# Four attention stages with layer normalisation, then a feed-forward block

A Trainium2 kernel in raw Bass, and a series of changes to it. Each change is traced through the code, then its result is given.

Four attention stages and a feed-forward block run over eight batches, with every matmul operand split into a high and a low part and products of the parts summed. Each stage's work is listed in `timetable` by slot, and `body_steps` folds the events of the preceding and following batch into one list of T slots, sorted by slot and then by position in `STEPS`. The tensor engine forms scores, transposes, weighted values and projections in PSUM, while the scalar, vector and pool engines evacuate, normalise and restack them, and the sync engine moves tiles to and from DRAM. `Tally` and `RingTally` turn a count of events into the semaphore value to await, and `turns` extends that count over a hardware loop. Buffers such as `psJ`, `psV`, `OG` and `OT` are reused, each under a semaphore raised by its last reader.

## The inputs

The reference program's inputs, by name, type and shape:

~~~text
x: float32 [8, 512, 512]
ctx_1024: float32 [8, 512, 512]
fside_Bx1xSxS2_0: float32 [8, 1, 512, 512]
mask_Bx1x1xS2_ik0: int32 [8, 1, 1, 512]
mask_1x1xSxS_ik0: int32 [1, 1, 512, 512]
L0_xattn_w_q: float32 [512, 1024]
L0_xattn_w_k: float32 [512, 1024]
L0_xattn_w_v: float32 [512, 1024]
L0_xattn_w_o: float32 [1024, 512]
L0_xattn_ln_g: float32 [512]
L0_xattn_ln_b: float32 [512]
L1_xattn_sa_wq: float32 [512, 512]
L1_xattn_sa_bq: float32 [512]
L1_xattn_sa_wk: float32 [512, 512]
L1_xattn_sa_bk: float32 [512]
L1_xattn_sa_wv: float32 [512, 512]
L1_xattn_sa_bv: float32 [512]
L1_xattn_sa_wo: float32 [512, 512]
L1_xattn_sa_bo: float32 [512]
L1_xattn_ca_wq: float32 [512, 512]
L1_xattn_ca_bq: float32 [512]
L1_xattn_ca_wk: float32 [512, 512]
L1_xattn_ca_bk: float32 [512]
L1_xattn_ca_wv: float32 [512, 512]
L1_xattn_ca_bv: float32 [512]
L1_xattn_ca_wo: float32 [512, 512]
L1_xattn_ca_bo: float32 [512]
L1_xattn_ff_w1: float32 [2048, 512]
L1_xattn_ff_b1: float32 [2048]
L1_xattn_ff_w2: float32 [512, 2048]
L1_xattn_ff_b2: float32 [512]
L1_xattn_ln1_g: float32 [512]
L1_xattn_ln1_b: float32 [512]
L1_xattn_ln2_g: float32 [512]
L1_xattn_ln2_b: float32 [512]
L1_xattn_ln3_g: float32 [512]
L1_xattn_ln3_b: float32 [512]
~~~

## The kernel

This version passes the check below. Parts that the changes do not touch are left out, as marked.

~~~python
from contextlib import ExitStack, contextmanager
B, S, D, FF = 8, 512, 512, 2048
P = 128
NT = S // P
KT = D // P
NF = FF // P
AD = 512
NG = AD // P
COL = {"SA": 0, "CA": 12, "FF": 24, "ZERO": 40}
NCOL = 40
CONSTS = 4
ROW = {"L0": 0, "SA": 1, "CA": 2, "FF": 3}
class Stage:
    def __init__(self, name, dk, block, src, res, dst, context, bias, norm, eps, rows, cols):
        self.name, self.dk, self.block = name, dk, block
        self.src, self.res, self.dst = src, res, dst
        self.context, self.bias, self.norm, self.eps = context, bias, norm, eps
        self.rows, self.cols = rows, cols
        self.heads = AD // dk
        self.per_group = P // dk
        self.steps = self.heads * NT
        self.scale = float(dk) ** -0.5
STAGES = [
    Stage("L0a", 64, 0, "x", "x", "half", True, "side", False, 0.0, None, "ZERO"),
    Stage("L0b", 64, 4, "x", "half", "x1", True, "side", True, 1e-6, "L0", "ZERO"),
    Stage("SA", 32, 8, "x1", "x1", "x2", False, "mask", True, 1e-5, "SA", "SA"),
    Stage("CA", 32, 12, "x2", "x2", "x3", True, None, True, 1e-5, "CA", "CA"),
]
FF_BLOCK, FF_EPS = 16, 1e-5
STEPS = [
    "PROB",
    "P_LO",
    "X_LO",
    "J_LO",
    "P_HI",
    "EXP",
    "SCORE",
    "X_TURN",
    "SIDE",
    "MAX",
    "PV",
    "HEAD_LO",
    "X_HI",
    "HEAD_SUM",
    "GROUP_HI",
    "GROUP_LO",
    "J_HI",
    "C_HI",
    "C_LO",
    "STACK",
    "RES",
    "OUT_SUM",
    "STATS",
    "VAR",
    "NORM",
    "ROWMASK",
    "JOB",
    "TURN",
    "LOAD_X", "LOAD_C", "LOAD_MASK", "LOAD_SIDE", "LOAD_RES",
    "STORE",
]
def timetable(st):
    T, NH = st.steps, st.heads
    wide = st.dk == 64
    ev = []
    def add(slot, step, what=0):
        ev.append((slot, step, what))
    def job(name, slots, later=0):
        for part, slot in enumerate(slots):
            add(slot, "JOB", (name, part))
        if name[0] != "OUT":
            add(slots[-1] + 1 + later, "J_HI", name)
            add(slots[-1] + 2 + later, "J_LO", name)
    for s in range(T):
        add(s, "SCORE", s)
        add(s, "MAX", s)
        add(s + 1, "EXP", s)
        add(s + 2, "PROB", s)
        add(s + 3, "TURN", s)
        add(s + 4, "P_HI", s)
        add(s + 5, "P_LO", s)
    for h in range(NH):
        for kt in range(NT):
            add(NT * h + (9, 9, 10, 10)[kt], "PV", (h, kt))
        add(NT * h + 11, "HEAD_LO", h)
        add(NT * h + 11, "HEAD_SUM", h)
        if h % st.per_group == st.per_group - 1:
            add(NT * h + 12, "GROUP_HI", h // st.per_group)
            add(NT * h + 13, "GROUP_LO", h // st.per_group)
        for piece in range(3):
            first = (-4, -3, -2) if wide else (-3, -2, -2)
            add(NT * h + (first[piece] if h % st.per_group == 0 else piece - 5), "STACK", (h, piece))
    span = T // NG
    for g in range(NG):
        at = span * (g - 1) + (0 if wide else 8)
        job(("Q", g), [at, at, at + 1, at + 1])
        k_at = at + (1 if wide else 2)
        job(("K", g), [k_at, k_at, k_at + 1, k_at + 1])
    if wide:
        job(("V", 0, 0), [-4, -4, -3, -3])
        job(("V", 0, 1), [-2, -2, -1, -1])
        job(("V", 1, 0), [4, 4, 5, 5], 1)
        job(("V", 1, 1), [6, 6, 7, 7])
    else:
        job(("V", 0, 0), [0, 1, 2, 3])
        job(("V", 0, 1), [4, 5, 6, 7])
        job(("V", 1, 0), [28, 29, 30, 31])
        job(("V", 1, 1), [32, 33, 34, 35])
    for tt in range(NT):
        x_at = -12 + tt if wide else -18 + tt + 2 * (tt // 2)
        add(x_at, "X_TURN", tt)
        add(x_at, "X_HI", tt)
        add(x_at + 1, "X_LO", tt)
        add(x_at - 6 if tt < 2 else x_at - (1 if wide else 3), "LOAD_X", tt)
        if st.context:
            c_at = x_at + (tt // 2 if wide else 1)
            add(c_at, "C_HI", tt)
            add(c_at + 1, "C_LO", tt)
            add(c_at - 7 if tt < 2 else c_at - 2, "LOAD_C", tt)
        step = 1 if wide else 2
        out = T + (11 + tt if wide else 12 + 3 * tt)
        job(("OUT", tt), [out] * 4 if wide else [out, out, out + 1, out + 1])
        add(T + 4 + tt, "LOAD_RES", tt)
        add(T + 8 + tt, "RES", tt)
        add(out + step, "OUT_SUM", tt)
        if st.norm:
            add(out + step + 1, "STATS", tt)
            add(out + step + 2, "VAR", tt)
        add(out + step + (4 if wide else 5), "NORM", tt)
        add(out + step + (5 if wide else 6), "STORE", tt)
        if st.bias == "side":
            add(tt - 4, "LOAD_SIDE", tt)
            add(tt - 1, "SIDE", tt)
    if st.bias == "side":
        add(-10, "LOAD_MASK")
        add(-6, "ROWMASK")
    return sorted(ev, key=lambda e: (e[0], STEPS.index(e[1])))
def body_steps(st, prev, nxt):
    T = st.steps
    ev = []
    for slot, step, what in timetable(st):
        off = -1 if slot >= T else 1 if slot < 0 else 0
        if off == 0 or (prev if off < 0 else nxt):
            ev.append((slot % T, STEPS.index(step), step, what, off))
    return [e[2:] for e in sorted(ev, key=lambda e: (e[0], e[1], e[4]))]
def prologue(st):
    return [(step, what, 0) for slot, step, what in timetable(st) if slot < 0]
def drain(st):
    return [(step, what, 0) for slot, step, what in timetable(st) if slot >= st.steps]
class Tally:
    def __init__(self, sem, unit=1, credit=0):
        self.sem, self.unit, self.credit = sem, unit, credit
        self.n, self.per, self.turn, self.marks = 0, 0, None, {}
    def next(self):
        self.n += 1
        return self.n - 1
    def mark(self, name):
        self.marks[name] = self.n - 1
    def marked(self, name):
        return self.marks.get(name)
    def done(self, n):
        v = self.unit * (n + 1) + self.credit
        return v if self.turn is None else self.turn * (self.per * self.unit) + v
class RingTally(Tally):
    def __init__(self, sems, unit=16, credit=0):
        Tally.__init__(self, None, unit, credit)
        self.sems = sems
    def slot(self, n):
        return n % len(self.sems)
    def sem_of(self, n):
        return self.sems[n % len(self.sems)]
    def done(self, n):
        R = len(self.sems)
        v = self.unit * (n // R + 1) + self.credit
        return v if self.turn is None else self.turn * (self.per // R * self.unit) + v
@contextmanager
def turns(eng, count, tallies):
    first = [t.n for t, _ in tallies]
    with eng.Fori(0, count) as r:
        for t, per in tallies:
            t.per, t.turn = per, r
        yield r
    for (t, per), n in zip(tallies, first):
        assert t.n - n == per, (t.sem, t.n - n, per)
        t.turn = None
        t.n += per * (count - 1)
        t.marks = {k: v + per * (count - 1) for k, v in t.marks.items()}
def build(nc, x, ctx_t, side, key_mask, pair_mask, w, rows, cols, out):
# ... lines 189 to 191 left out
    ALU, ACT = mybir.AluOpType, mybir.ActivationFunctionType
    BIG = 3.0e38
    FILL = 1.0e30
    dram = {"x": x, "out": out}
    for name in ("half", "x1", "x2", "x3"):
        dram[name] = nc.dram_tensor(name, (B, S, D), F32, kind="Internal").ap()
    with ExitStack() as stack:
        def sb(name, shape, dt=F32):
            return stack.enter_context(nc.sbuf_tensor(name, shape, dt))
        def sem(name):
            return stack.enter_context(nc.semaphore(name))
        W = sb("W", [P, 8, KT, D], F32R)
        R = sb("R", [P, 8, KT, D], F32R)
        cT = R[:, 0:2]
        VAL = R[:, 2:4].rearrange("p a k n -> p (a k n)").rearrange("p (k n) -> p k n", k=NT)
        PT = [R[:, 4 + 2 * i:6 + 2 * i] for i in range(2)]
        xT = sb("xT", [P, 2, KT, S], F32R)
        RAW = sb("RAW", [P, 4, D])
        xs, cs = RAW[:, 0:2], RAW[:, 2:4]
        QK = sb("QK", [P, 4, S], F32R)
        QS = sb("QS", [P, 2, 3, S], F32R)
        PR = sb("PR", [P, 4, S])
        FB = sb("FB", [P, NT, S])
        OT = sb("OT", [P, 2, NG, S], F32R)
        OG = sb("OG", [P, S])
        Y = sb("Y", [P, NT, D])
        ROWS = sb("ROWS", [P, 3, D])
        COLS = sb("COLS", [P, NCOL + NG])
        MN = sb("MN", [P, 8])
        SM = sb("SM", [P, 8])
        RS = sb("RS", [P, 8])
        ID = sb("ID", [P, P])
        ST = sb("ST", [P, NT, 6])
        MV = sb("MV", [P, NT, 2])
        VE = sb("VE", [P, NT])
        RD = sb("RD", [P, NT])
        CONST = sb("CONST", [P, 3])
        EPS = {1e-6: 1, 1e-5: 2}
        HF = PR
        HH, HL = QK[:, :], QS.rearrange("p r c n -> p (r c) n")[:, 0:4]
        psS = stack.enter_context(nc.psum_tensor("psS", [P, 2, 512], F32))
        psT = stack.enter_context(nc.psum_tensor("psT", [P, 3, 512], F32))
        psJ = stack.enter_context(nc.psum_tensor("psJ", [P, 2, 512], F32))
        psV = stack.enter_context(nc.psum_tensor("psV", [P, 512], F32))
# ... lines 236 to 287 left out
        def w_part(b, part):
            return (W if b < 4 else R)[:, 2 * (b % 4) + part]
        def f32(ap):
            return ap.bitcast(F32)
        def counts(st):
            T, H = st.steps, st.heads
            return dict(xs=NT, x_hi=NT, cs=KT, cs_hi=KT, cs_lo=KT, s=T, s_full=T, exp=T, recip=T, p=T, t=T, t_hi=T,
                        pv=H, pv_half=H, pv_evac=H, o_hi=NG, o_lo=NG, j=2 * NG + 3 * NT, j_own=2 * NG + 3 * NT,
                        j_hi=2 * NG + NT, stack=H, pieces=3 * H, mask=1, mask_ready=1, side=NT, side_ready=NT, res=NT, y=NT, mv=NT,
                        var=NT, rstd=NT, y_norm=NT, gain=NT, y_done=NT, y_sum=NT)
        def turned(st, k):
            return psT[:, 1 if k == st.steps - 1 else k % 3]
        def bias_col(st, which, g):
            return COL[st.cols] + (0 if st.cols == "ZERO" else "QKV".index(which) * NG) + g
        def value_part(st, name, part):
            half, pair, n = name[1], name[2], st.heads // 2
            v = VAL[:, 2 * pair:2 * pair + 2].rearrange("p t (h c) -> p t h c", c=2 * st.dk)
            return v[:, :, half * n:(half + 1) * n, part * st.dk:(part + 1) * st.dk]
        def projected(st, n):
            return psJ[:, n % 2].rearrange("p (t h c) -> p t h c", t=2, c=st.dk)
        def new_stage(tal, st):
            for t in tal.values():
                t.marks.clear()
# ... lines 311 to 324 left out
        def _(sp):
# ... lines 326 to 329 left out
            for tt in range(NT):
                sp.sem_inc(y_stored[tt], 16)
            sp.dma_start(COLS[:, 0:NCOL], cols).then_inc(rows_full, 16)
            def load_x(src, b, tt):
                n = tal["x_hi"].next()
                sp.wait_ge(x_hi, tal["x_hi"].done(n - 2))
                i = tal["xs"].next()
                sp.dma_start(xs[:, tal["xs"].slot(i)], dram[src][b, tt * P:(tt + 1) * P, :]).then_inc(
                    tal["xs"].sem_of(i), 16)
            def load_w(src):
                n = tal["w_lo"].next()
                sp.wait_ge(w_lo, tal["w_lo"].done(n - 4))
                i = tal["ws"].next()
                sp.dma_start(RAW[:, tal["ws"].slot(i)], src).then_inc(tal["ws"].sem_of(i), 16)
            def load_c(st, b, tt):
                n = tal["cs_lo"].next()
                sp.wait_ge(cs_lo, tal["cs_lo"].done(n - 2))
                i = tal["cs"].next()
                sp.dma_start(cs[:, tal["cs"].slot(i)], ctx_t[b, tt * P:(tt + 1) * P, :]).then_inc(
                    tal["cs"].sem_of(i), 16)
            def load_res(res, b, tt):
                i = tal["y"].next()
                sp.wait_ge(y_stored[tt], tal["y"].done(i - NT))
                sp.dma_start(Y[:, tt], dram[res][b, tt * P:(tt + 1) * P, :]).then_inc(y_full[tt], 16)
            def store(name, norm, b, tt):
                which, ready = ("y_done", y_done) if norm else ("y_norm", y_norm)
                n = tal[which].next()
                sp.wait_ge(ready, tal[which].done(n))
                sp.dma_start(dram[name][b, tt * P:(tt + 1) * P, :], Y[:, tt]).then_inc(y_stored[tt], 16)
            def begin(rows, bias_row, blocks):
                for b in blocks:
                    for kt in range(KT):
                        load_w(w[b, kt * P:(kt + 1) * P, :])
                if tal["y"].n:
                    for tt in range(NT):
                        sp.wait_ge(y_stored[tt], tal["y"].done(tal["y"].n - NT + tt))
                if rows is not None:
                    for k in range(0 if bias_row else 1, 3):
                        sp.dma_start(ROWS[:, k], rows_d(rows, k)).then_inc(rows_full, 16)
                sp.wait_ge(w_lo, tal["w_lo"].done(tal["w_lo"].n - 1))
            def rows_d(name, k):
                return rows[ROW[name], k:k + 1, :].to_broadcast([P, D])
            for st in STAGES:
                new_stage(tal, st)
                begin(st.rows, st.cols != "ZERO", range(st.block, st.block + 4))
                if st.bias == "mask":
                    for qt in range(NT):
                        i = tal["side"].next()
                        sp.dma_start(FB[:, qt].bitcast(I32), pair_mask[0, 0, qt * P:(qt + 1) * P, :]).then_inc(
                            tal["side"].sem_of(i), 16)
                def run(steps, batch):
                    for step, k, off in steps:
                        b = batch + off
# ... lines 383 to 392 left out
                        elif step == "LOAD_MASK":
                            last = tal["side_ready"].marked(NT - 1)
                            if last is not None:
                                sp.wait_ge(side_ready, tal["side_ready"].done(last))
                            sp.dma_start(ROWS[:, 0].bitcast(I32), key_mask[b, 0, 0:1, :].to_broadcast([P, S])).then_inc(
                                mask_full, 16)
                        elif step == "LOAD_SIDE":
                            i = tal["side"].next()
                            last = tal["s"].marked(st.steps - NT + k)
                            if last is not None:
                                sp.wait_ge(s_evac, tal["s"].done(last))
                            sp.dma_start(FB[:, k], side[b, 0, k * P:(k + 1) * P, :]).then_inc(tal["side"].sem_of(i), 16)
                        elif step == "LOAD_RES":
                            load_res(st.res, b, k)
                        elif step == "STORE":
                            store(st.dst, st.norm, b, k)
                stage_loop(sp, tal, st, ["xs", "x_hi", "s", "y"] +
                           ([] if st.norm else ["y_norm"]), run)
                if st.norm:
                    tal["y_norm"].n += B * NT
            begin("FF", True, range(FF_BLOCK, FF_BLOCK + 8))
            def ff_inputs(b):
                for tt in range(NT):
                    load_x("x3", b, tt)
            def ff_residuals(b):
                for tt in range(NT):
                    load_res("x3", b, tt)
            def ff_stores(b):
                for tt in range(NT):
                    store("out", True, b, tt)
            ff_inputs(0)
            with turns(sp, B - 1, [(tal[k], NT) for k in ("xs", "x_hi", "y", "y_done")]) as r:
                ff_residuals(r)
                ff_inputs(r + 1)
                ff_stores(r)
            ff_residuals(B - 1)
            ff_stores(B - 1)
            for tt in range(NT):
                sp.wait_ge(y_stored[tt], tal["y"].done(tal["y"].n - NT + tt))
        @block.tensor
        def _(pe):
            tal = dict(xs=RingTally(xs_full), w_lo=Tally(w_lo, credit=4), cs_lo=Tally(cs_lo, credit=2), s=Tally(s_evac, credit=2),
                       p=Tally(p_ready), t=Tally(t_evac, credit=2), pv=Tally(pv_evac, credit=1),
                       o_lo=Tally(o_lo, credit=1), j=Tally(j_evac, credit=2), stack=Tally(stacked, unit=3))
            pe.sem_inc(h_used, 4)
            pe.wait_ge(ident_ready, 1)
            def three(dst, a, b, first=True, last=True):
                nc.tensor.matmul(dst, a[0], b[0], start=first, stop=False)
                nc.tensor.matmul(dst, a[0], b[1], start=False, stop=False)
                return nc.tensor.matmul(dst, a[1], b[0], start=False, stop=last)
            def parts(t, kt, cols):
                return [t[:, p, kt, cols] for p in range(2)]
            def w_parts(b, kt, cols):
                return [w_part(b, p)[:, kt, cols] for p in range(2)]
            def x_turn(tt, psum=psT, ring="t", evac=t_evac, full=t_full):
                i = tal["xs"].next()
                n = tal[ring].next()
                pe.wait_ge(tal["xs"].sem_of(i), tal["xs"].done(i))
                pe.wait_ge(evac, tal[ring].done(n - 2))
                for kt in range(KT):
                    mm = nc.tensor.transpose(psum[:, n % 2, kt * P:(kt + 1) * P],
                                             xs[:, tal["xs"].slot(i), kt * P:(kt + 1) * P], ID[:, :])
                mm.then_inc(full, 1)
            def weights(count):
                for _ in range(count):
                    n = tal["w_lo"].next()
                pe.wait_ge(w_lo, tal["w_lo"].done(n))
            for st in STAGES:
# ... lines 461 to 493 left out
                def values(h, kt):
                    if kt == 0:
                        n = tal["pv"].next()
                        pe.wait_ge(t_evac, tal["t"].done(tal["t"].marked(("turned", NT * h + NT - 1))))
                        pe.wait_ge(pv_evac, tal["pv"].done(n - 1))
                    if h % (st.heads // 2) == 0 and kt % 2 == 0:
# ... lines 500 to 505 left out
                    if kt == NT - 1:
                        mm.then_inc(pv_full, 1)
                def job(name, part):
                    if part == 0:
                        n = tal["j"].next()
                        tal["j"].mark(name)
                        if name == ("Q", 0):
                            pe.wait_ge(j_evac, tal["j"].done(tal["j"].marked(("x", NT - 1))))
                        if name == ("K", 0) and st.context:
                            pe.wait_ge(cs_lo, tal["cs_lo"].done(tal["cs_lo"].marked(NT - 1)))
                        if name == ("OUT", 0):
                            pe.wait_ge(o_lo, tal["o_lo"].done(tal["o_lo"].marked(NG - 1)))
                        pe.wait_ge(j_evac, tal["j"].done(n - 2))
                    n = tal["j"].n - 1
                    kind, last = name[0], part == KT - 1
                    if kind in "QK":
                        cols = slice(name[1] * P, (name[1] + 1) * P)
                        data, b = (xT, 0) if kind == "Q" else (src, 1)
                        mm = three(psJ[:, n % 2], w_parts(b, part, cols), parts(data, part, slice(0, S)), part == 0, last)
                    elif kind == "OUT":
                        tile = slice(name[1] * P, (name[1] + 1) * P)
                        mm = three(psJ[:, n % 2], parts(OT, part, tile), w_parts(3, part, slice(0, D)), part == 0, last)
                    else:
                        half, which = AD // 2, part // 2
                        tile = slice((2 * name[2] + which) * P, (2 * name[2] + which + 1) * P)
                        for kt in (0, 1) if part % 2 == 0 else (2, 3):
                            mm = three(psJ[:, n % 2, which * half:(which + 1) * half], parts(src, kt, tile),
                                       w_parts(2, kt, slice(name[1] * half, (name[1] + 1) * half)), kt == 0, kt == KT - 1)
                    if last:
                        mm.then_inc(j_full, 1)
                def run(steps, batch):
                    for step, k, _ in steps:
                        if step == "SCORE":
# ... lines 539 to 558 left out
            def up(f, x_last):
                n = tal["u"].next()
                if f == 0:
                    pe.wait_ge(t_evac, tal["t"].done(x_last))
                pe.wait_ge(h_full, tal["u"].done(n - 2))
                for kt in range(KT):
                    mm = three(psS[:, n % 2], w_parts(f // 4, kt, slice((f % 4) * P, (f % 4 + 1) * P)),
                               parts(xT, kt, slice(0, S)), kt == 0, kt == KT - 1)
                mm.then_inc(u_full, 1)
            def down(f):
                n = tal["h"].next()
                pe.wait_ge(h_lo, tal["h"].done(n))
                if f == 0:
                    for tt in range(NT):
                        i = tal["acc"].next()
                    pe.wait_ge(acc_evac, tal["acc"].done(i - NT))
                for tt in range(NT):
                    h = [t[:, n % 4, tt * P:(tt + 1) * P] for t in (HH, HL)]
                    mm = three(acc[tt], h, w_parts(4 + f // 4, f % 4, slice(0, D)), f == 0, f == NF - 1)
                mm.then_inc(h_used, 1)
            def ff(x_last, nxt):
                up(0, x_last)
                up(1, None)
                for f in range(2, NF):
                    up(f, None)
                    down(f - 2)
                for f in range(2):
                    if nxt:
                        x_turn(2 * f)
                        x_turn(2 * f + 1)
                    down(NF - 2 + f)
# ... lines 590 to 595 left out
        def _(act):
# ... lines 597 to 603 left out
            def split_hi(dst, src, which, done):
                i = tal[which].next()
                act.wait_ge(tal[which].sem_of(i), tal[which].done(i))
                nc.scalar.activation(dst, src[:, tal[which].slot(i)], ACT.Copy).then_inc(done, 1)
            def x_hi_part(tt, psum=psT, ring="t", full=t_full):
                n = tal[ring].next()
                act.wait_ge(full, tal[ring].done(n))
                nc.scalar.activation(xT[:, 0, :, tt * P:(tt + 1) * P],
                                     psum[:, n % 2].rearrange("p (k t) -> p k t", k=KT), ACT.Copy).then_inc(x_hi, 1)
            for st in STAGES:
                dk = st.dk
# ... lines 615 to 635 left out
                def head_lo(h):
                    g, j = divmod(h, st.per_group)
                    n = tal["pv"].next()
                    act.wait_ge(pv_full, tal["pv"].done(n))
                    if j == 0:
                        i = tal["o_lo"].next()
                        act.wait_ge(o_lo, tal["o_lo"].done(i - 1))
                    nc.scalar.activation(OG[j * dk:(j + 1) * dk, :], psV[dk:2 * dk], ACT.Copy).then_inc(pv_half, 1)
                def group_hi(g):
                    last = tal["j"].marked(("OUT", NT - 1))
                    if g == 0 and last is not None:
                        act.wait_ge(j_full, tal["j"].done(last))
                    col = bias_col(st, "V", g)
                    act.wait_ge(pv_evac, tal["pv_evac"].done(tal["pv_evac"].n - 1))
                    nc.scalar.activation(OT[:, 0, g], OG[:, :], ACT.Identity, bias=COLS[:, col:col + 1]).then_inc(o_hi, 1)
                def run(steps, batch):
                    for step, k, _ in steps:
                        if step == "EXP":
# ... lines 654 to 689 left out
            def relu(f):
                n = tal["u"].next()
                i = tal["h"].next()
                act.wait_ge(u_full, tal["u"].done(n))
                act.wait_ge(h_lo, tal["h"].done(i - 4))
                nc.scalar.activation(HF[:, n % 4], psS[:, n % 2], ACT.Relu,
                                     bias=COLS[:, COL["FF"] + f:COL["FF"] + f + 1]).then_inc(h_full, 1)
# ... lines 697 to 706 left out
        def _(dve):
# ... lines 708 to 726 left out
            def gate():
                dve.sem_inc(gate_dve, 1)
            def x_lo_part(tt, psum=psT, ring="t", evac=t_evac):
                n = tal[ring].next()
                i = tal["x_hi"].next()
                dve.wait_ge(x_hi, tal["x_hi"].done(i))
                hi, lo = (xT[:, p, :, tt * P:(tt + 1) * P] for p in range(2))
                nc.vector.tensor_tensor(lo, psum[:, n % 2].rearrange("p (k t) -> p k t", k=KT), f32(hi),
                                        ALU.subtract).then_inc(evac, 1)
            def split_lo(dst, hi, src, ring, which, split, done):
                n = tal[which].next()
                dve.wait_ge(split, tal[which].done(n))
                nc.vector.tensor_tensor(dst, src[:, n % ring], f32(hi), ALU.subtract).then_inc(done, 1)
            def stats(tt, wait_sem, wait_value):
                dve.wait_ge(wait_sem, wait_value)
                n = tal["y_sum"].next()
                nc.vector.bn_stats(ST[:, tt], Y[:, tt]).then_inc(y_sum, 1)
                dve.wait_ge(y_sum, tal["y_sum"].done(n))
                gate()
                nc.vector.bn_aggr(MV[:, tt], ST[:, tt]).then_inc(mv_ready, 1)
            def normalise(tt):
                n = tal["rstd"].next()
                i = tal["gain"].next()
                m = tal["mv"].next()
                dve.wait_ge(mv_ready, tal["mv"].done(m))
                nc.vector.scalar_tensor_tensor(out=Y[:, tt], in0=Y[:, tt], scalar=MV[:, tt, 0:1], in1=ROWS[:, 1],
                                               op0=ALU.subtract, op1=ALU.mult).then_inc(y_gain, 1)
                dve.wait_ge(rstd, tal["rstd"].done(n))
                dve.wait_ge(y_gain, tal["gain"].done(i))
                nc.vector.scalar_tensor_tensor(out=Y[:, tt], in0=Y[:, tt], scalar=RD[:, tt:tt + 1], in1=ROWS[:, 2],
                                               op0=ALU.mult, op1=ALU.add).then_inc(y_done, 1)
            rows_seen = 16
            for st in STAGES:
# ... lines 760 to 803 left out
                def head_sum(h):
                    j = h % st.per_group
                    n = tal["pv_half"].next()
                    og = OG[j * dk:(j + 1) * dk, :]
                    dve.wait_ge(pv_half, tal["pv_half"].done(n))
                    nc.vector.tensor_tensor(og, psV[0:dk], og, ALU.add).then_inc(pv_evac, 1)
                def group_lo(g):
                    i = tal["o_hi"].next()
                    col = bias_col(st, "V", g)
                    dve.wait_ge(o_hi, tal["o_hi"].done(i))
                    nc.vector.scalar_tensor_tensor(
                        out=OT[:, 1, g], in0=OG[:, :], scalar=COLS[:, col:col + 1], in1=f32(OT[:, 0, g]),
                        op0=ALU.add, op1=ALU.subtract).then_inc(o_lo, 1)
                def out_sum(tt):
                    n = tal["j"].next()
                    tal["j_own"].next()
                    tal["j_own"].mark(tt)
                    i = tal["y"].next()
                    dve.wait_ge(j_full, tal["j"].done(n))
                    if st.cols != "ZERO":
                        m = tal["res"].next()
                        dve.wait_ge(res_ready, tal["res"].done(m))
                    else:
                        dve.wait_ge(y_full[tt], tal["y"].done(i))
                    nc.vector.tensor_tensor(Y[:, tt], psJ[:, n % 2], Y[:, tt], ALU.add).then_inc(j_evac, 1)
                def run(steps, batch):
                    for step, k, _ in steps:
                        if step == "P_LO":
# ... lines 832 to 868 left out
                        elif step == "NORM":
                            if st.norm:
                                normalise(k)
                            else:
                                dve.wait_ge(j_evac, tal["j_own"].done(tal["j_own"].marked(k)))
                                dve.sem_inc(y_norm, 1)
                        elif step == "ROWMASK":
                            i = tal["mask"].next()
                            tal["mask_ready"].next()
                            dve.wait_ge(mask_full, tal["mask"].done(i))
                            nc.vector.tensor_scalar(ROWS[:, 0], ROWS[:, 0].bitcast(I32), 0.0, -FILL, ALU.is_equal,
                                                    ALU.mult).then_inc(mask_ready, 1)
                stage_loop(dve, tal, st, ["x_hi", "s", "exp", "t_hi", "t", "pv_half", "o_hi", "j", "j_hi", "j_own", "y"],
                           run)
            tal.update(h=Tally(h_full, credit=2), used=Tally(h_used, credit=4), hi=Tally(h_hi))
            acc = [psJ[:, 0], psJ[:, 1], psV[:, :], psT[:, 2]]
            for b in range(8):
                for kt in range(KT):
                    split_lo(w_part(b, 1)[:, kt], w_part(b, 0)[:, kt], RAW, 4, "w_hi", w_hi, w_lo)
            rows_seen += 48
            dve.wait_ge(rows_full, rows_seen)
            def hidden(f):
                n = tal["h"].next()
                i = tal["used"].next()
                m = tal["hi"].next()
                dve.wait_ge(h_full, tal["h"].done(n))
                dve.wait_ge(h_used, tal["used"].done(i - 4))
                nc.vector.tensor_copy(HH[:, n % 4], HF[:, n % 4]).then_inc(h_hi, 1)
                dve.wait_ge(h_hi, tal["hi"].done(m))
                nc.vector.tensor_tensor(HL[:, n % 4], HF[:, n % 4], f32(HH[:, n % 4]), ALU.subtract).then_inc(h_lo, 1)
            def results():
                dve.wait_ge(h_used, tal["used"].done(tal["used"].n - 1))
                own = []
                for tt in range(NT):
                    m = tal["res"].next()
                    own.append(tal["acc_own"].next())
                    dve.wait_ge(res_ready, tal["res"].done(m))
                    nc.vector.tensor_tensor(Y[:, tt], acc[tt], Y[:, tt], ALU.add).then_inc(acc_evac, 1)
                for tt in range(NT):
                    stats(tt, acc_evac, tal["acc_own"].done(own[tt]))
                for tt in range(NT):
                    normalise(tt)
            for tt in range(NT):
                x_lo_part(tt)
            per = dict(x_hi=NT, t=NT, h=NF, used=NF, hi=NF, res=NT, acc_own=NT, rstd=NT, y_sum=NT, mv=NT, gain=NT)
            with turns(dve, B - 1, [(tal[k], per[k]) for k in per]):
                for f in range(NF):
                    hidden(f)
                for tt in range(NT):
                    x_lo_part(tt)
                results()
            for f in range(NF):
                hidden(f)
            results()
        @block.gpsimd
        def _(pool):
            tal = dict(recip=Tally(recip_done), y=RingTally(y_full), mv=Tally(mv_ready), var=Tally(var_eps),
                       j=Tally(j_evac, credit=2), s=Tally(s_full), p=Tally(p_ready), pieces=Tally(stacked),
                       res=Tally(res_ready), rstd=Tally(rstd))
            last_op = [None]
            def settle(shifts):
                sems = dict(p=p_ready, pieces=stacked, res=res_ready, rstd=rstd)
                if last_op[0] and (shifts or last_op[0] == "pieces"):
                    own = tal[last_op[0]]
                    pool.wait_ge(sems[last_op[0]], own.done(own.n - 1))
            def issued(which):
                last_op[0] = which
                tal[which].next()
            nc.gpsimd.memset(ID[:, :], 0.0).then_inc(ident_zero, 1)
            pool.wait_ge(ident_zero, 1)
            nc.gpsimd.affine_select(out=ID[:, :], in_=ID[:, :], compare_op=ALU.not_equal, fill=1.0, base=0,
                                    pattern=[[-1, P]], channel_multiplier=1).then_inc(ident_ready, 1)
            pool.wait_ge(const_ready, CONSTS)
            def gate():
                pool.sem_inc(gate_pool, 1)
            def residual(tt):
                i = tal["y"].next()
                settle(False)
                pool.wait_ge(y_full[tt], tal["y"].done(i))
                issued("res")
                nc.gpsimd.tensor_tensor(Y[:, tt], Y[:, tt], ROWS[:, 0], ALU.add).then_inc(res_ready, 1)
            def deviation(tt, eps):
                n = tal["mv"].next()
                i = tal["var"].next()
                settle(False)
                pool.wait_ge(mv_ready, tal["mv"].done(n))
                nc.gpsimd.tensor_tensor(VE[:, tt:tt + 1], MV[:, tt, 1:2], CONST[:, EPS[eps]:EPS[eps] + 1],
                                        ALU.add).then_inc(var_eps, 1)
                pool.wait_ge(var_eps, tal["var"].done(i))
                issued("rstd")
                nc.gpsimd.tensor_tensor(RD[:, tt:tt + 1], VE[:, tt:tt + 1], CONST[:, 0:1], ALU.pow).then_inc(rstd, 1)
            rows_seen = 16
            for st in STAGES:
                new_stage(tal, st)
                if st.rows:
                    rows_seen += 16 * (3 if st.cols != "ZERO" else 2)
                    pool.wait_ge(rows_full, rows_seen)
                def stack_piece(h, piece):
                    if piece == 0:
                        if h % st.per_group == 0:
                            split = tal["j"].marked(("K", h // st.per_group))
                            pool.wait_ge(j_evac, tal["j"].done(split))
                        used = tal["s"].marked((h - 2) % st.heads * NT + NT - 1)
                        if used is not None:
                            pool.wait_ge(s_full, tal["s"].done(used))
                    settle(True)
                    gate()
# ... lines 976 to 979 left out
                    pair = [src[:, 0:3:2], src[:, 1:3], src[:, 3] if dk == 64 else src[:, 0:4:3]][piece]
                    to = dst[0:dk, 2] if dk == 64 and piece == 2 else dst[piece * dk:(piece + 1) * dk, 0:2]
                    nc.gpsimd.tensor_scalar(to, pair, 1.0, 1.0, ALU.mult, ALU.mult).then_inc(stacked, 1)
                def run(steps, batch):
                    for step, k, _ in steps:
                        if step == "SCORE":
                            tal["s"].next()
                            tal["s"].mark(k)
                        elif step in ("J_LO", "X_LO", "OUT_SUM"):
                            tal["j"].next()
                            tal["j"].mark(k)
                        elif step == "STACK":
                            stack_piece(*k)
                        elif step == "PROB":
                            n = tal["recip"].next()
                            settle(False)
                            pool.wait_ge(recip_done, tal["recip"].done(n))
                            gate()
                            issued("p")
                            nc.gpsimd.tensor_scalar(PR[:, k % 4], PR[:, k % 4], RS[:, k % 8:k % 8 + 1], 1.0, ALU.mult,
                                                    ALU.mult).then_inc(p_ready, 1)
                        elif step == "RES" and st.cols != "ZERO":
                            residual(k)
                        elif step == "VAR" and st.norm:
                            deviation(k, st.eps)
                stage_loop(pool, tal, st, ["recip", "j", "s", "p", "pieces"] + (["y"] if st.cols != "ZERO" else []), run)
                if st.cols == "ZERO":
                    tal["y"].n += B * NT
            rows_seen += 48
            pool.wait_ge(rows_full, rows_seen)
            with turns(pool, B, [(tal[k], NT) for k in ("y", "mv", "var", "res", "rstd")]):
                for tt in range(NT):
                    residual(tt)
                for tt in range(NT):
                    deviation(tt, FF_EPS)
def kernel(**inputs):
    import numpy as np
    import concourse.bacc as bacc
    from concourse import mybir
    from concourse.bass_utils import run_bass_kernel_spmd
    a = {k: np.asarray(v) for k, v in inputs.items()}
    h = AD
    l0 = lambda k: a["L0_xattn_" + k]
    l1 = lambda k: a["L1_xattn_" + k]
    blocks = []
    for half in range(2):
        cut = slice(half * h, (half + 1) * h)
        blocks += [l0("w_q")[:, cut], l0("w_k")[:, cut], l0("w_v")[:, cut], l0("w_o")[cut, :]]
    for p in ("sa", "ca"):
        blocks += [l1(f"{p}_w{m}").T for m in "qkvo"]
    blocks += [l1("ff_w1")[i * 512:(i + 1) * 512, :].T for i in range(FF // 512)]
    blocks += [l1("ff_w2")[:, i * 512:(i + 1) * 512].T for i in range(FF // 512)]
    columns = lambda v: v.reshape(-1, P).T
    arrays = {
        "x": a["x"],
        "ctx_t": a["ctx_1024"].transpose(0, 2, 1),
        "side": a["fside_Bx1xSxS2_0"],
        "key_mask": a["mask_Bx1x1xS2_ik0"].reshape(B, 1, 1, S),
        "pair_mask": a["mask_1x1xSxS_ik0"],
        "w": np.stack(blocks),
        "rows": np.stack([
            np.stack([l0("ln_b"), l0("ln_g"), l0("ln_b")]),
            np.stack([l1("sa_bo"), l1("ln1_g"), l1("ln1_b")]),
            np.stack([l1("ca_bo"), l1("ln2_g"), l1("ln2_b")]),
            np.stack([l1("ff_b2"), l1("ln3_g"), l1("ln3_b")])]),
        "cols": np.concatenate([columns(l1(f"{p}_b{m}")) for p in ("sa", "ca") for m in "qkv"]
                               + [columns(l1("ff_b1"))], axis=1),
    }
    nc = bacc.Bacc("TRN2", target_bir_lowering=False, num_devices=1, dynamic_dma_scratch_size=1024)
    feed, aps = {}, []
    for name, v in arrays.items():
        v = np.ascontiguousarray(v)
        feed[f"in_{name}"] = v
        aps.append(nc.dram_tensor(f"in_{name}", v.shape, mybir.dt.from_np(v.dtype), kind="ExternalInput").ap())
    out = nc.dram_tensor("result", (B, S, D), mybir.dt.float32, kind="ExternalOutput").ap()
    build(nc, *aps, out)
    r = run_bass_kernel_spmd(nc, [feed], core_ids=[0])
    return r.results[0]["result"]
~~~

## The check

Each version is built for the chip and then run in the instruction-level simulator with its race detector on. The run must end, and the outputs must be finite and agree with the reference within bounds. A version can fail by a data race (a PSUM bank conflict among them), a semaphore race, a deadlock, NaN or inf, wrong values, a read of memory that it has not written, or a refusal by the build. The simulator fills memory that was never written with NaN and refuses most reads of bytes that still belong to an earlier tile.

## Change 1, to the kernel above

~~~diff
--- before.py
+++ after.py
@@ -31,6 +31,7 @@
     "PROB",
     "P_LO",
     "X_LO",
+    "HEAD_SUM",
     "J_LO",
     "P_HI",
     "EXP",
@@ -41,7 +42,6 @@
     "PV",
     "HEAD_LO",
     "X_HI",
-    "HEAD_SUM",
     "GROUP_HI",
     "GROUP_LO",
     "J_HI",
@@ -83,10 +83,10 @@
         for kt in range(NT):
             add(NT * h + (9, 9, 10, 10)[kt], "PV", (h, kt))
         add(NT * h + 11, "HEAD_LO", h)
-        add(NT * h + 11, "HEAD_SUM", h)
+        add(NT * h + 12, "HEAD_SUM", h)
         if h % st.per_group == st.per_group - 1:
-            add(NT * h + 12, "GROUP_HI", h // st.per_group)
-            add(NT * h + 13, "GROUP_LO", h // st.per_group)
+            add(NT * h + 13, "GROUP_HI", h // st.per_group)
+            add(NT * h + 14, "GROUP_LO", h // st.per_group)
         for piece in range(3):
             first = (-4, -3, -2) if wide else (-3, -2, -2)
             add(NT * h + (first[piece] if h % st.per_group == 0 else piece - 5), "STACK", (h, piece))
@@ -421,10 +421,13 @@
                 for tt in range(NT):
                     store("out", True, b, tt)
             ff_inputs(0)
-            with turns(sp, B - 1, [(tal[k], NT) for k in ("xs", "x_hi", "y", "y_done")]) as r:
-                ff_residuals(r)
-                ff_inputs(r + 1)
+            ff_residuals(0)
+            ff_inputs(1)
+            with turns(sp, B - 2, [(tal[k], NT) for k in ("xs", "x_hi", "y", "y_done")]) as r:
                 ff_stores(r)
+                ff_residuals(r + 1)
+                ff_inputs(r + 2)
+            ff_stores(B - 2)
             ff_residuals(B - 1)
             ff_stores(B - 1)
             for tt in range(NT):
~~~

The change moves `HEAD_SUM`, `GROUP_HI` and `GROUP_LO` one slot later, places `HEAD_SUM` ahead of `J_LO`, and rotates the sync engine's feed-forward loop so that it begins with `ff_stores`. Two things are to be checked: whether `pv_half`, `pv_evac` and `o_lo` still order every access to `psV` and `OG`, and whether the rotated loop keeps the transfer order and the counts awaited on `y_stored`, `x_hi` and `y_done`.

`PV` of head h stands in slots 4h+9 and 4h+10, `HEAD_LO` in 4h+11, `HEAD_SUM` now in 4h+12, and the next head's `PV` in 4h+13. `head_lo` copies `psV[dk:2 * dk]` into `OG` and raises `pv_half`; `head_sum` awaits it, reads `psV[0:dk]` and raises `pv_evac`, which the next head's first matmul awaits. Both reads of the bank therefore precede its overwriting. At a group's end `group_hi` (4h+13) awaits `pv_evac`, `group_lo` (4h+14) awaits `o_hi`, and the `HEAD_LO` that opens the next group (4h+15) awaits `o_lo`. The last `GROUP_LO` falls in T+10, ahead of the first `OUT` job in T+11 or T+12. Every access to `OG` stays ordered.

With B = 8 the sync engine issues inputs 0, residuals 0, inputs 1, then six times stores r, residuals r+1, inputs r+2, then stores 6, residuals 7, stores 7. Written out, that is the old sequence exactly. Each turn advances `xs`, `x_hi`, `y` and `y_done` by 4, and `y` still totals 4 + 24 + 4 = 32. `load_res` awaits `i - NT`, the preceding batch's store, already issued, so the awaited counts are unchanged.

Verdict: it passes the check.

Result: the version passed the check.

## Change 2, to the kernel above

~~~diff
--- before.py
+++ after.py
@@ -118,7 +118,7 @@
             add(c_at + 1, "C_LO", tt)
             add(c_at - 7 if tt < 2 else c_at - 2, "LOAD_C", tt)
         step = 1 if wide else 2
-        out = T + (11 + tt if wide else 12 + 3 * tt)
+        out = T + (13 + tt if wide else 12 + 3 * tt)
         job(("OUT", tt), [out] * 4 if wide else [out, out, out + 1, out + 1])
         add(T + 4 + tt, "LOAD_RES", tt)
         add(T + 8 + tt, "RES", tt)
~~~

The change starts the four `OUT` jobs of the stages with `dk` 64 two slots later, and with them their sums, normalisation and stores. Two things are to be checked: whether jobs and evacuations keep one common order in the two banks of `psJ` under `j_evac`, and whether the `j_full` wait in `group_hi` covers the preceding batch's last `OUT` job before `OT` is overwritten.

In the body of a `dk` 64 stage (T = 32) the jobs now follow as `("K", 2)` in slots 9 and 10, `OUT` 0 to 3 in 13 to 16, `("Q", 3)` from 16 and `("K", 3)` from 17. In slot 16 the `OUT` job has offset -1 and sorts ahead of `Q`. The vector engine evacuates in the same order: `J_LO` of `("K", 2)` in 12, `OUT_SUM` in 14 to 17, `J_LO` of `("Q", 3)` in 19. Each job awaits the evacuation two jobs back, so the two banks of `psJ` hold.

`GROUP_HI` of group 0 follows head 1 and stands in slot 4 + 12 = 16. `OUT` 3 of the preceding batch stands in T + 16, which folds to slot 16 as well, and `STEPS` lists `GROUP_HI` ahead of `JOB`. When `group_hi(0)` looks up `("OUT", NT - 1)`, that job has not been reached: the mark is an older batch's, or `last is not None` is false and no wait is issued.

Its other wait, on `pv_evac`, reaches back through `HEAD_SUM` to `PV` of head 1 in slots 13 and 14. Nothing orders the write of `OT[:, 0, 0]` behind the `OUT` 3 matmuls that read it.

Verdict: it fails with a data race.

Result: the version failed with a data race.

~~~text
RaceCondition: Single-core race (core 0)
WRITE(OT) without proper synchronization with prior op READ(OT) which is PE instruction #788, but this WRITE is only synchronized with PE instructions through #784.
Prior Instruction I-2213 :  PE Matmult out=[dt.float32@psJ_set+512:[[1024, 128], [1, 512]]] in=[dt.float32r@W_set+14336:[[16384, 128], [1, 512]], dt.float32r@OT_set+384:[[4096, 128], [1, 128]]] start_tensor_calc=False stop_tensor_calc=False tile_size=(128, 128) tile_position=(0, 0) 
Current Instruction I-13176 : ACT Activation wait:S[pv_evac]>=R[Activation_tmp_13173] out=[dt.float32r@OT_set:[[4096, 128], [1, 512]]] in=[dt.float32@OG_set:[[512, 128], [1, 512]], dt.float32@COLS_set+40:[[44, 128], [1, 1]], 1, 0] func=ActivationFunctionType.Identity  update:S[o_hi]++1
~~~

## Change 3, to the kernel above

~~~diff
--- before.py
+++ after.py
@@ -32,15 +32,16 @@
     "P_LO",
     "X_LO",
     "J_LO",
-    "P_HI",
     "EXP",
     "SCORE",
-    "X_TURN",
     "SIDE",
     "MAX",
     "PV",
+    "TURN",
+    "X_TURN",
+    "P_HI",
+    "X_HI",
     "HEAD_LO",
-    "X_HI",
     "HEAD_SUM",
     "GROUP_HI",
     "GROUP_LO",
@@ -65,28 +66,28 @@
     ev = []
     def add(slot, step, what=0):
         ev.append((slot, step, what))
-    def job(name, slots, later=0):
+    def job(name, slots):
         for part, slot in enumerate(slots):
             add(slot, "JOB", (name, part))
         if name[0] != "OUT":
-            add(slots[-1] + 1 + later, "J_HI", name)
-            add(slots[-1] + 2 + later, "J_LO", name)
+            add(slots[-1] + 1, "J_HI", name)
+            add(slots[-1] + 2, "J_LO", name)
     for s in range(T):
         add(s, "SCORE", s)
         add(s, "MAX", s)
         add(s + 1, "EXP", s)
         add(s + 2, "PROB", s)
         add(s + 3, "TURN", s)
-        add(s + 4, "P_HI", s)
-        add(s + 5, "P_LO", s)
+        add(s + 3, "P_HI", s)
+        add(s + 4, "P_LO", s)
     for h in range(NH):
         for kt in range(NT):
             add(NT * h + (9, 9, 10, 10)[kt], "PV", (h, kt))
         add(NT * h + 11, "HEAD_LO", h)
-        add(NT * h + 11, "HEAD_SUM", h)
+        add(NT * h + 12, "HEAD_SUM", h)
         if h % st.per_group == st.per_group - 1:
-            add(NT * h + 12, "GROUP_HI", h // st.per_group)
-            add(NT * h + 13, "GROUP_LO", h // st.per_group)
+            add(NT * h + 13, "GROUP_HI", h // st.per_group)
+            add(NT * h + 14, "GROUP_LO", h // st.per_group)
         for piece in range(3):
             first = (-4, -3, -2) if wide else (-3, -2, -2)
             add(NT * h + (first[piece] if h % st.per_group == 0 else piece - 5), "STACK", (h, piece))
@@ -97,10 +98,10 @@
         k_at = at + (1 if wide else 2)
         job(("K", g), [k_at, k_at, k_at + 1, k_at + 1])
     if wide:
-        job(("V", 0, 0), [-4, -4, -3, -3])
-        job(("V", 0, 1), [-2, -2, -1, -1])
-        job(("V", 1, 0), [4, 4, 5, 5], 1)
-        job(("V", 1, 1), [6, 6, 7, 7])
+        job(("V", 0, 0), [4, 4, 5, 5])
+        job(("V", 0, 1), [6, 6, 7, 7])
+        job(("V", 1, 0), [10, 10, 11, 11])
+        job(("V", 1, 1), [11, 11, 12, 12])
     else:
         job(("V", 0, 0), [0, 1, 2, 3])
         job(("V", 0, 1), [4, 5, 6, 7])
@@ -118,7 +119,7 @@
             add(c_at + 1, "C_LO", tt)
             add(c_at - 7 if tt < 2 else c_at - 2, "LOAD_C", tt)
         step = 1 if wide else 2
-        out = T + (11 + tt if wide else 12 + 3 * tt)
+        out = T + (13 + tt if wide else 12 + 3 * tt)
         job(("OUT", tt), [out] * 4 if wide else [out, out, out + 1, out + 1])
         add(T + 4 + tt, "LOAD_RES", tt)
         add(T + 8 + tt, "RES", tt)
~~~

The change brings `P_HI` and `P_LO` forward a slot, reorders steps within a slot, delays `HEAD_SUM` and the group steps, and moves the wide stages' `V` and `OUT` jobs later. Two things are to be checked: whether each half of `VAL` is rewritten after its last reader and before its next, and whether `group_hi` overwrites `OT` only after the preceding batch's last `OUT` job.

`value_part` gives heads 0 to 3 of a wide stage (T = 32) to half 0 of `VAL` and heads 4 to 7 to half 1. Half 0 is last read by `PV` of head 3 in slots 21 and 22, half 1 by head 7 in slot 38, which is slot 6 of the next body. The new `V` jobs begin in slot 4 for half 0 and slot 10 for half 1, behind those reads on the tensor queue. The Trainium skill's page "TensorE: Matmul & The Clock Gate" states that matmuls complete in program order, so a job's `j_full` covers the reads too. `J_HI` and `J_LO` write half 0 in slots 6 to 9 and half 1 in 12 to 14. Pair 0 is done in slot 7 and read in 9, pair 1 done in 9 and read in 10, and half 1 read from 25. Each rewrite falls between its readers.

`OUT` 3 folds to slot 16, and `GROUP_HI` of group 0 moves to 4 + 13 = 17. The scalar engine marks `("OUT", 3)` only at `OUT_SUM`, in slot 17 behind `GROUP_HI`, so the `j_full` wait of `group_hi(0)` does not name that job; but `P_HI` of step 14, in slot 17 ahead of `GROUP_HI`, awaits `TURN` 14, which the tensor engine issues behind `OUT` 3, the last reader of `OT`. `group_lo` writes only after `o_hi`. In the narrow stages the slots are 22 and 25.

Verdict: it passes the check.

Result: the version passed the check.

## Change 4, to the kernel above

~~~diff
--- before.py
+++ after.py
@@ -31,6 +31,7 @@
     "PROB",
     "P_LO",
     "X_LO",
+    "HEAD_SUM",
     "J_LO",
     "P_HI",
     "EXP",
@@ -41,7 +42,6 @@
     "PV",
     "HEAD_LO",
     "X_HI",
-    "HEAD_SUM",
     "GROUP_HI",
     "GROUP_LO",
     "J_HI",
@@ -83,10 +83,10 @@
         for kt in range(NT):
             add(NT * h + (9, 9, 10, 10)[kt], "PV", (h, kt))
         add(NT * h + 11, "HEAD_LO", h)
-        add(NT * h + 11, "HEAD_SUM", h)
+        add(NT * h + 12, "HEAD_SUM", h)
         if h % st.per_group == st.per_group - 1:
-            add(NT * h + 12, "GROUP_HI", h // st.per_group)
-            add(NT * h + 13, "GROUP_LO", h // st.per_group)
+            add(NT * h + 13, "GROUP_HI", h // st.per_group)
+            add(NT * h + 14, "GROUP_LO", h // st.per_group)
         for piece in range(3):
             first = (-4, -3, -2) if wide else (-3, -2, -2)
             add(NT * h + (first[piece] if h % st.per_group == 0 else piece - 5), "STACK", (h, piece))
@@ -896,30 +896,38 @@
                 nc.vector.tensor_copy(HH[:, n % 4], HF[:, n % 4]).then_inc(h_hi, 1)
                 dve.wait_ge(h_hi, tal["hi"].done(m))
                 nc.vector.tensor_tensor(HL[:, n % 4], HF[:, n % 4], f32(HH[:, n % 4]), ALU.subtract).then_inc(h_lo, 1)
-            def results():
+            def sums():
                 dve.wait_ge(h_used, tal["used"].done(tal["used"].n - 1))
-                own = []
                 for tt in range(NT):
                     m = tal["res"].next()
-                    own.append(tal["acc_own"].next())
+                    tal["acc_own"].next()
+                    tal["acc_own"].mark(tt)
                     dve.wait_ge(res_ready, tal["res"].done(m))
                     nc.vector.tensor_tensor(Y[:, tt], acc[tt], Y[:, tt], ALU.add).then_inc(acc_evac, 1)
-                for tt in range(NT):
-                    stats(tt, acc_evac, tal["acc_own"].done(own[tt]))
-                for tt in range(NT):
-                    normalise(tt)
+            def statistics(tt):
+                stats(tt, acc_evac, tal["acc_own"].done(tal["acc_own"].marked(tt)))
+            def batch(prev, nxt):
+                for f in range(NF):
+                    hidden(f)
+                    if prev and 1 <= f < 1 + NT:
+                        statistics(f - 1)
+                    if prev and 6 <= f < 6 + NT:
+                        normalise(f - 6)
+                if nxt:
+                    for tt in range(NT):
+                        x_lo_part(tt)
+                sums()
             for tt in range(NT):
                 x_lo_part(tt)
+            batch(False, True)
             per = dict(x_hi=NT, t=NT, h=NF, used=NF, hi=NF, res=NT, acc_own=NT, rstd=NT, y_sum=NT, mv=NT, gain=NT)
-            with turns(dve, B - 1, [(tal[k], per[k]) for k in per]):
-                for f in range(NF):
-                    hidden(f)
-                for tt in range(NT):
-                    x_lo_part(tt)
-                results()
-            for f in range(NF):
-                hidden(f)
-            results()
+            with turns(dve, B - 2, [(tal[k], per[k]) for k in per]):
+                batch(True, True)
+            batch(True, False)
+            for tt in range(NT):
+                statistics(tt)
+            for tt in range(NT):
+                normalise(tt)
         @block.gpsimd
         def _(pool):
             tal = dict(recip=Tally(recip_done), y=RingTally(y_full), mv=Tally(mv_ready), var=Tally(var_eps),
@@ -1007,11 +1015,15 @@
                     tal["y"].n += B * NT
             rows_seen += 48
             pool.wait_ge(rows_full, rows_seen)
-            with turns(pool, B, [(tal[k], NT) for k in ("y", "mv", "var", "res", "rstd")]):
+            for tt in range(NT):
+                residual(tt)
+            with turns(pool, B - 1, [(tal[k], NT) for k in ("y", "mv", "var", "res", "rstd")]):
+                for tt in range(NT):
+                    deviation(tt, FF_EPS)
                 for tt in range(NT):
                     residual(tt)
-                for tt in range(NT):
-                    deviation(tt, FF_EPS)
+            for tt in range(NT):
+                deviation(tt, FF_EPS)
 def kernel(**inputs):
     import numpy as np
     import concourse.bacc as bacc
~~~

The change delays the head-sum and group steps by a slot and defers each feed-forward batch's statistics and normalisation into the next batch's `hidden` loop, with the pool loop rotated to match. Two things are to be checked: whether the waits on `y_done`, `mv_ready`, `rstd` and `res_ready` form no cycle between engines, and whether the `acc_own` marks give `statistics` the right `acc_evac` value in every turn.

During batch k, `batch` runs `statistics` of k-1 behind `hidden(1)` to `hidden(4)`, `normalise` behind `hidden(6)` to `hidden(9)`, then `x_lo_part` for k+1, then `sums`. The pool queue has deviations k-1, then residuals k; the sync queue has stores k-1, residuals k, inputs k+1. `mv_ready` releases `deviation`, `rstd` releases `normalise`, `y_done` releases the store, `y_stored` the load, `y_full` the `residual`, and in this block `res_ready` is awaited only in `sums`, behind all of these. The inputs of k+1, queued after those stores, are read by `x_turn` on the tensor queue, behind `down(13)`, while `hidden` awaits no `down` beyond `down(11)`; the vector queue needs them first in `x_lo_part`, also behind `normalise`. Every link leads to a later point of the vector queue, so no circle closes.

`sums` marks `acc_own` tile by tile: counts 0 to 3 for batch 0. Inside `turns`, `done` adds 4r, so turn r awaits the sums of batch r. The body's own `sums` moves the marks to 4 to 7, and on leaving, `turns` adds 4 * (6 - 1) = 20, giving 24 to 27, which is batch 6, as `batch(True, False)` needs. Its `sums` marks 28 to 31 for the closing `statistics`. Every call awaits its own tile.

Verdict: it passes the check.

Result: the version passed the check.

## Change 5, to the kernel above

~~~diff
--- before.py
+++ after.py
@@ -32,14 +32,15 @@
     "P_LO",
     "X_LO",
     "J_LO",
-    "P_HI",
     "EXP",
     "SCORE",
+    "TURN",
     "X_TURN",
     "SIDE",
     "MAX",
     "PV",
     "HEAD_LO",
+    "P_HI",
     "X_HI",
     "HEAD_SUM",
     "GROUP_HI",
@@ -55,7 +56,6 @@
     "NORM",
     "ROWMASK",
     "JOB",
-    "TURN",
     "LOAD_X", "LOAD_C", "LOAD_MASK", "LOAD_SIDE", "LOAD_RES",
     "STORE",
 ]
@@ -77,8 +77,8 @@
         add(s + 1, "EXP", s)
         add(s + 2, "PROB", s)
         add(s + 3, "TURN", s)
-        add(s + 4, "P_HI", s)
-        add(s + 5, "P_LO", s)
+        add(s + 3, "P_HI", s)
+        add(s + 4, "P_LO", s)
     for h in range(NH):
         for kt in range(NT):
             add(NT * h + (9, 9, 10, 10)[kt], "PV", (h, kt))
@@ -118,7 +118,7 @@
             add(c_at + 1, "C_LO", tt)
             add(c_at - 7 if tt < 2 else c_at - 2, "LOAD_C", tt)
         step = 1 if wide else 2
-        out = T + (11 + tt if wide else 12 + 3 * tt)
+        out = T + (13 + tt if wide else 12 + 3 * tt)
         job(("OUT", tt), [out] * 4 if wide else [out, out, out + 1, out + 1])
         add(T + 4 + tt, "LOAD_RES", tt)
         add(T + 8 + tt, "RES", tt)
~~~

The change puts `TURN` earlier in its slot, brings `P_HI` and `P_LO` one slot forward, and starts the wide stages' `OUT` jobs two slots later. Two things are to be checked: whether the `j_full` wait in `group_hi` holds back writes to `OT` until the preceding batch's last `OUT` job has read it, and whether `P_HI` writes a `PT` buffer only after `values` has finished reading it.

`GROUP_HI` of group 0 follows head 1 of a wide stage (T = 32) and stays in slot 4 + 12 = 16. The four `OUT` jobs now stand in T + 13 to T + 16, so the last folds to slot 16 of the next body, and the new `STEPS` still lists `GROUP_HI` ahead of `JOB`. At `group_hi(0)` the mark `("OUT", NT - 1)` is therefore an older batch's, or absent, in which case `last is not None` skips the wait. The `pv_evac` wait reaches back to `PV` of head 1, in slots 13 and 14. `TURN` moved ahead of `JOB` within its slot, so a transpose awaited there does not cover the job either. The scalar engine may write `OT[:, 0, 0]` while `OUT` 3 of the preceding batch has yet to read it.

`PT` has two buffers, so head h+2 reuses that of head h. Its first `P_HI` is in slot 4h+11, copying the result of `TURN` in the same slot, which the tensor engine issues after `PV` of head h in 4h+10. The Trainium skill's page "TensorE: Matmul & The Clock Gate" has matmuls complete in program order, so those reads are over and `PT` holds. The unordered pair is the one on `OT`.

Verdict: it fails with a data race.

Result: the version failed with a data race.

~~~text
RaceCondition: Single-core race (core 0)
WRITE(OT) without proper synchronization with prior op READ(OT) which is PE instruction #792, but this WRITE is only synchronized with PE instructions through #790.
Prior Instruction I-2219 :  PE Matmult out=[dt.float32@psJ_set+512:[[1024, 128], [1, 512]]] in=[dt.float32r@W_set+14336:[[16384, 128], [1, 512]], dt.float32r@OT_set+384:[[4096, 128], [1, 128]]] start_tensor_calc=False stop_tensor_calc=False tile_size=(128, 128) tile_position=(0, 0) 
Current Instruction I-13176 : ACT Activation wait:S[pv_evac]>=R[Activation_tmp_13173] out=[dt.float32r@OT_set:[[4096, 128], [1, 512]]] in=[dt.float32@OG_set:[[512, 128], [1, 512]], dt.float32@COLS_set+40:[[44, 128], [1, 1]], 1, 0] func=ActivationFunctionType.Identity  update:S[o_hi]++1
~~~
